# A change to a kernel

A Trainium2 kernel in raw Bass. Each change is traced through the code before it is run; then its result is given, and at the end why.

## The kernel

This version passes the check below.

~~~python
from contextlib import ExitStack
import concourse.bass as bass
from concourse import mybir
F32 = mybir.dt.float32
BF16 = mybir.dt.bfloat16
F16 = mybir.dt.float16
I32 = mybir.dt.int32
ALU = mybir.AluOpType
ACT = mybir.ActivationFunctionType
AX = mybir.AxisListType
P = 128
B = 1024
T = B // P
S = 16
D = 16
Q = S * D
F = 39
K = 16
H = D
R = 8
GF = P // (2 * R)
G = -(-F // GF)
W = GF * R
HI = 2 * GF
HP = H // 2
N1, N2 = 512, 256
M1, M2 = N1 // P, N2 // P
DC = 16
EPAD = Q + 2 * R
GA = 3
FIELDS_A = 10
LP = 125
LMAX = 10
T2 = T // 2
HB = T2 * P
def window_grid():
    width = S * K
    grid = []
    for g in range(G):
        fields = range(g * GF, min((g + 1) * GF, F))
        bounds = [(max(0, (width * i + width - 1) // F - R + 1), width * i // F) for i in fields]
        fits = [(q0, step) for q0 in range(bounds[0][0], bounds[0][1] + 1) for step in (6, 7)
                if all(lo <= q0 + 13 * (n // 2) + step * (n % 2) <= hi for n, (lo, hi) in enumerate(bounds))]
        grid.append(fits[0])
    return grid
GRID = window_grid()
assert GRID[GA][0] >= FIELDS_A * D - R and GRID[GA - 1][0] + 13 * 3 + 7 + R <= FIELDS_A * D
def small_tables(rows):
    return [(f, n // LP) for f, n in enumerate(rows) if n % LP == 0 and n <= LP * LMAX]
def tower(nc, ids, small_ids, tables, tab_small, x0, w_top1_z, w_top1_d, w_top2, dense_t, params, meets, consts,
          small, out):
    NS = len(small)
    AT = [sum(j for f, j in small[:n]) for n in range(NS + 1)]
    SLOTS = AT[NS]
    large = [f for f in range(S) if f not in [f for f, j in small]]
    large_a = [f for f in large if f < FIELDS_A]
    large_b = [f for f in large if f >= FIELDS_A]
    late = [[n for n in (2 * t, 2 * t + 1) if n < NS] for t in range(3)]
    assert sum(len(n) for n in late) == NS
    with ExitStack() as ctx:
        def sb(name, shape, dt=F32):
            return ctx.enter_context(nc.sbuf_tensor(name, shape, dt))
        def psum(name, shape, dt=F32):
            return ctx.enter_context(nc.psum_tensor(name, shape, dt))
        def sem(name):
            return ctx.enter_context(nc.semaphore(name))
        ids_sb = sb("ids_sb", [P, T, S], I32)
        cst = sb("cst", [P, P + K + 2 + SLOTS])
        ident = cst[:, 0:P]
        same_k = cst[:, P:P + K]
        of_h = cst[:, P + K:P + K + 2]
        slot_row = cst[:, P + K + 2:]
        meets_sb = sb("meets_sb", [P, G, D, W], BF16)
        params_sb = sb("params_sb", [P, G * K + 2 * H + 2 + M1 + 2 * M2])
        alpha_sb = params_sb[:, 0:G * K].rearrange("p (g k) -> p g k", k=K)
        w_sb = params_sb[:, G * K:G * K + 2 * H].rearrange("p (q h) -> p q h", h=H)
        hv_sb = params_sb[:, G * K + 2 * H:G * K + 2 * H + 2]
        b1_sb = params_sb[:, G * K + 2 * H + 2:][:, 0:M1]
        b2_sb = params_sb[:, G * K + 2 * H + 2 + M1:][:, 0:M2]
        w3_sb = params_sb[:, G * K + 2 * H + 2 + M1 + M2:]
        alpha_pad = sb("alpha_pad", [P, G, 3, 2 * P - K], BF16)
        alpha3 = alpha_pad[:, :, :, P - K:P]
        alpha_r = sb("alpha_r", [P, 2, G, K])
        wbd = sb("wbd", [P, 2, H, K])
        a1t_sb = sb("a1t_sb", [P, 2, 2, P])
        coef = sb("coef", [P, G, HP, 2, K])
        w1_sb = sb("w1_sb", [P, 2, N1])
        w1d_sb = sb("w1d_sb", [DC, N1])
        w2_sb = sb("w2_sb", [P, M1, N2])
        dense_sb = sb("dense_sb", [DC, B])
        tab_sb = sb("tab_sb", [LP, SLOTS, D])
        tab3 = sb("tab3", [LP, SLOTS, 3, D], BF16)
        tab_r = sb("tab_r", [LP, SLOTS, D])
        ids_bc = sb("ids_bc", [LP, NS, B], F16)
        onehot = sb("onehot", [LP, SLOTS, HB], BF16)
        x_rep = sb("x_rep", [P, 2, G, HP, P])
        e_sb = sb("e_sb", [P, T, EPAD])
        e_both = sb("e_both", [P, 2, G, R, 2, GF])
        early = sb("early", [P, max(G * HP * P, NS * B)])
        x_sb = early[:, 0:G * HP * P].rearrange("p (g c b) -> p g c b", g=G, c=HP)
        ids_wide = early[0:LP, 0:NS * B].bitcast(I32).rearrange("p (a n b) -> p a n b", a=2, n=NS)
        z_sb = sb("z_sb", [P, 2, 2, P])
        h1_sb = sb("h1_sb", [P, M1, P])
        h2_sb = sb("h2_sb", [P, M2, P])
        y_sb = sb("y_sb", [P, T])
        ea = [psum(f"ea{i}", [P, 4, P]) for i in range(2)]
        eb = [psum(f"eb{i}", [P, 4, P]) for i in range(2)]
        hp1 = [psum(f"hp1_{i}", [P, 4, P]) for i in range(2)]
        zp = psum("zp", [P, 4, P])
        hp2 = psum("hp2", [P, 4, P])
        h2_ps, y_ps = hp2[:, 0:M2, :], hp2[:, M2, 0:1]
        s_ids = sem("s_ids")
        s_cst = sem("s_cst")
        s_params = sem("s_params")
        s_meets = [sem(f"s_meets_{i}") for i in range(3)]
        s_small_ids = [sem(f"s_small_ids_{i}") for i in range(4)]
        s_tab = sem("s_tab")
        s_w1 = sem("s_w1")
        s_w2 = sem("s_w2")
        s_xa = [sem("s_xa_0"), sem("s_xa_1")]
        s_xb = [sem("s_xb_0"), sem("s_xb_1")]
        s_ea = [sem("s_ea_0"), sem("s_ea_1")]
        s_eb = [sem("s_eb_0"), sem("s_eb_1")]
        e_pad = sem("e_pad")
        ids_cast = sem("ids_cast")
        tab_step = sem("tab_step")
        tab_ready = sem("tab_ready")
        oh_ready = sem("oh_ready")
        oh_done = sem("oh_done")
        oh_taken = sem("oh_taken")
        split_step = sem("split_step")
        alpha_split = sem("alpha_split")
        wbd_ready = sem("wbd_ready")
        pad_ready = sem("pad_ready")
        a1t_done = sem("a1t_done")
        a1t_copied = sem("a1t_copied")
        coef_done = sem("coef_done")
        coef_ready = sem("coef_ready")
        wina_ready = sem("wina_ready")
        winb_ready = sem("winb_ready")
        eta_done = sem("eta_done")
        etb_done = sem("etb_done")
        x_ready = sem("x_ready")
        z_done = sem("z_done")
        z_ready = sem("z_ready")
        h1_done = sem("h1_done")
        h1_ready = sem("h1_ready")
        h2_done = sem("h2_done")
        h2_ready = sem("h2_ready")
        y_done = sem("y_done")
        y_ready = sem("y_ready")
        s_out = sem("s_out")
        def flat(bank):
            return bank.rearrange("p a b -> p (a b)")
        def a1t_bank(g):
            return [zp, hp2][g % 2][:, 0:2, 0:W]
        def coef_bank(g):
            return flat(ea[g % 2][:, 0:2, :])
        def oh_bank(half, n):
            bank = [eb, hp1][half][n % 2]
            return flat(bank[:])[:, 0:T2 * 3 * D].rearrange("p (t s d) -> p t s d", s=3, d=D)
        block = ctx.enter_context(nc.Block())
        @block.sync
        def _(sp):
            sp.dma_start(ids_sb[:], ids.rearrange("(p t) f -> p t f", t=T)).then_inc(s_ids, 16)
            def load_small_ids(half, ns, landed):
                sp.dma_start(ids_wide[:, half, ns, :],
                             small_ids[:, half, ns, :].broadcast_to([LP, ns.stop - ns.start, HB])).then_inc(landed, 16)
            def load_meets(n, gs):
                sp.dma_start(meets_sb[:, gs], meets[:, gs]).then_inc(s_meets[n], 16)
            load_small_ids(0, slice(0, 1), s_small_ids[0])
            sp.dma_start(params_sb[:], params).then_inc(s_params, 16)
            sp.dma_start(cst[:], consts).then_inc(s_cst, 16)
            load_meets(0, slice(0, 1))
            sp.dma_start(tab_sb[:], tab_small).then_inc(s_tab, 16)
            load_small_ids(0, slice(1, 3), s_small_ids[1])
            load_meets(1, slice(1, 3))
            load_small_ids(0, slice(3, NS), s_small_ids[2])
            load_meets(2, slice(3, G))
            load_small_ids(1, slice(0, NS), s_small_ids[3])
            def load_x0(t, slot, gs, landed):
                src = x0[bass.ds(t, 1), gs.start:gs.stop].rearrange("t g q n -> q (t g) n")
                for place in range(R):
                    sp.dma_start(x_rep[HI * place:HI * (place + 1), slot, gs.start:gs.stop, :, :]
                                 .rearrange("q g c b -> q g (c b)"), src).then_inc(landed, 16)
            load_x0(0, 0, range(GA), s_xa[0])
            load_x0(0, 0, range(GA, G), s_xb[0])
            sp.dma_start(w1_sb[:], w_top1_z.rearrange("(q p) n -> p q n", p=P)).then_inc(s_w1, 16)
            sp.dma_start(w1d_sb[:], w_top1_d).then_inc(s_w1, 16)
            sp.dma_start(dense_sb[:], dense_t).then_inc(s_w1, 16)
            sp.dma_start(w2_sb[:], w_top2.rearrange("(m p) n -> p m n", p=P)).then_inc(s_w2, 16)
            load_x0(1, 1, range(GA), s_xa[1])
            load_x0(1, 1, range(GA, G), s_xb[1])
            with sp.Fori(1, T // 2) as i:
                for slot in range(2):
                    sp.wait_ge(x_ready, (2 * i + slot - 2) * G + GA)
                    load_x0(2 * i + slot, slot, range(GA), s_xa[slot])
                    sp.wait_ge(x_ready, (2 * i + slot - 1) * G)
                    load_x0(2 * i + slot, slot, range(GA, G), s_xb[slot])
            sp.wait_ge(y_ready, T)
            sp.dma_start(out.rearrange("(p t) o -> p (t o)", t=T), y_sb[:]).then_inc(s_out, 16)
            sp.wait_ge(s_out, 16)
        @block.gpsimd
        def _(pool):
            nc.gpsimd.memset(e_sb[:, :, Q:], 0.0).then_inc(e_pad, 1)
            pool.wait_ge(s_ids, 16)
            for t in range(T):
                for s_e, fields in ((s_ea, large_a), (s_eb, large_b)):
                    if t >= 2:
                        pool.wait_ge(s_e[t % 2], 16 * len(fields) * (t // 2))
                    for f in fields:
                        pool.indirect_dma_start(e_sb[:, t, f * D:(f + 1) * D], None, tables[f],
                                                bass.IndirectOffsetOnAxis(ids_sb[:, t, f:f + 1], 0))\
                            .then_inc(s_e[t % 2], 16)
        @block.tensor
        def _(pe):
            def look_up(half, n):
                pe.wait_ge(oh_ready, half * NS + n + 1)
                if half == 0 and n >= 2:
                    pe.wait_ge(oh_taken, n - 1)
                for c in range(T2):
                    for j in range(AT[n], AT[n + 1]):
                        last = nc.tensor.matmul(oh_bank(half, n)[:, c, :, :], onehot[:, j, c * P:(c + 1) * P],
                                                tab3[:, j, :, :], start=(j == AT[n]), stop=(j == AT[n + 1] - 1))
                last.then_inc(oh_done, 1)
            def a1t(g):
                if g in (0, 1, 3):
                    pe.wait_ge(s_meets[(g + 1) // 2], 16)
                if g >= 2:
                    pe.wait_ge(a1t_copied, g - 1)
                for dh in range(2):
                    for d in range(D // 2):
                        for part in range(3):
                            first = dh == 0 and d == 0 and part == 0
                            last = nc.tensor.matmul(
                                a1t_bank(g)[:, dh, :], alpha_pad[:, g, part, P - K - K * d:2 * P - K - K * d],
                                meets_sb[:, g, dh * D // 2 + d, :], start=first,
                                stop=(d == D // 2 - 1 and part == 2), skip_group_check=True)
                last.then_inc(a1t_done, 1)
            def coefficients(g):
                pe.wait_ge(a1t_copied, g + 1)
                if g >= 2:
                    pe.wait_ge(coef_ready, g - 1)
                for dh in range(2):
                    last = nc.tensor.matmul(coef_bank(g), a1t_sb[:, g % 2, dh, :], wbd[:, dh, :, :],
                                            start=(dh == 0), stop=(dh == 1))
                last.then_inc(coef_done, 1)
            pe.wait_ge(alpha_split, 1)
            a1t(0)
            a1t(1)
            pe.wait_ge(wbd_ready, 1)
            pe.wait_ge(s_cst, 16)
            coefficients(0)
            a1t(2)
            coefficients(1)
            pe.wait_ge(tab_ready, 1)
            for n in range(NS):
                look_up(0, n)
                if n + 3 < G:
                    a1t(n + 3)
                if n + 2 < G:
                    coefficients(n + 2)
            pe.wait_ge(oh_taken, NS)
            def windows_a(t, slot):
                pe.wait_ge(wina_ready, t + 1)
                for g in range(GA):
                    last = nc.tensor.transpose(ea[slot][:, g, :],
                                               e_both[:, slot, g].rearrange("p r h i -> p (r h i)"), ident)
                last.then_inc(eta_done, 1)
            def windows_b(t, slot):
                pe.wait_ge(winb_ready, t + 1)
                for g in range(GA, G):
                    last = nc.tensor.transpose(eb[slot][:, g - GA, :],
                                               e_both[:, slot, g].rearrange("p r h i -> p (r h i)"), ident)
                last.then_inc(etb_done, 1)
            def z_sum(t, slot, g):
                pe.wait_ge(x_ready, t * G + g + 1)
                for pair in range(HP):
                    zh, c = pair // 4, pair % 4
                    last = nc.tensor.matmul(zp[32 * c:32 * c + 32, zh, :],
                                            coef[:, g, pair, :, :].rearrange("p h k -> p (h k)"),
                                            x_sb[:, g, pair, :],
                                            start=(g == 0 and zh == 0), stop=(g == G - 1), skip_group_check=True)
                last.then_inc(z_done, 1)
            def layer1(t, slot):
                for m in range(M1):
                    nc.tensor.matmul(hp1[m // 2][:, m % 2, :], w1d_sb[:, m * P:(m + 1) * P],
                                     dense_sb[:, bass.ds(t * P, P)], start=(m % 2 == 0), stop=False,
                                     skip_group_check=True)
                pe.wait_ge(z_ready, t + 1)
                for half in range(2):
                    for m in range(M1 // 2):
                        cols = slice((2 * half + m) * P, (2 * half + m + 1) * P)
                        for k in range(2):
                            last = nc.tensor.matmul(hp1[half][:, m, :], w1_sb[:, k, cols], z_sb[:, slot, k, :],
                                                    start=False, stop=(k == 1), skip_group_check=True)
                    last.then_inc(h1_done, 1)
            def layer2(t):
                for k in range(M1):
                    pe.wait_ge(h1_ready, M1 * t + k + 1)
                    for m in range(M2):
                        last = nc.tensor.matmul(h2_ps[:, m, :], w2_sb[:, k, m * P:(m + 1) * P], h1_sb[:, k, :],
                                                start=(k == 0 and m == 0), stop=(k == M1 - 1), skip_group_check=True)
                last.then_inc(h2_done, 1)
            def layer3(t):
                pe.wait_ge(h2_ready, t + 1)
                for k in range(M2):
                    last = nc.tensor.matmul(y_ps, h2_sb[:, k, :], w3_sb[:, k:k + 1],
                                            start=(k == 0), stop=(k == M2 - 1))
                last.then_inc(y_done, 1)
            def chunk(t, slot, first=False, last=False, looked_up=0):
                if not first:
                    if looked_up:
                        pe.wait_ge(oh_taken, looked_up)
                    layer1(t - 1, 1 - slot)
                windows_b(t, slot)
                z_sum(t, slot, 0)
                z_sum(t, slot, 1)
                if not first:
                    layer2(t - 1)
                lookups = late[t] if isinstance(t, int) and t < len(late) else []
                for n in lookups[0:1]:
                    look_up(1, n)
                z_sum(t, slot, 2)
                if not last:
                    windows_a(t + 1, 1 - slot)
                z_sum(t, slot, 3)
                for n in lookups[1:]:
                    look_up(1, n)
                if not first:
                    layer3(t - 1)
                z_sum(t, slot, 4)
            pe.wait_ge(coef_ready, G)
            windows_a(0, 0)
            pe.wait_ge(s_w1, 48)
            pe.wait_ge(s_w2, 16)
            chunk(0, 0, first=True)
            chunk(1, 1, looked_up=NS + late[0][-1] + 1)
            chunk(2, 0, looked_up=NS + late[1][-1] + 1)
            pe.wait_ge(oh_taken, 2 * NS)
            with pe.Fori(0, 2) as i:
                chunk(2 * i + 3, 1)
                chunk(2 * i + 4, 0)
            chunk(T - 1, 1, last=True)
            layer1(T - 1, 1)
            layer2(T - 1)
            layer3(T - 1)
        @block.vector
        def _(dve):
            steps = [0]
            def step(ins):
                steps[0] += 1
                ins.then_inc(split_step, 1)
                dve.wait_ge(split_step, steps[0])
            def make_onehots(half, n):
                dve.wait_ge(ids_cast, half * NS + n + 1)
                if half == 1:
                    dve.wait_ge(oh_done, n + 1)
                for j in range(AT[n], AT[n + 1]):
                    last = nc.vector.tensor_scalar(onehot[:, j, :], ids_bc[:, n, half * HB:(half + 1) * HB],
                                                   slot_row[0:LP, j:j + 1], None, ALU.is_equal)
                last.then_inc(oh_ready, 1)
            def take_rows(half, n):
                dve.wait_ge(oh_done, half * NS + n + 1)
                f = small[n][0]
                nc.vector.tensor_reduce(e_sb[:, T2 * half:T2 * (half + 1), f * D:(f + 1) * D],
                                        oh_bank(half, n).rearrange("p t s d -> p t d s"),
                                        AX.X, ALU.add).then_inc(oh_taken, 1)
            nc.vector.memset(alpha_pad[:], 0.0).then_inc(pad_ready, 1)
            dve.wait_ge(pad_ready, 1)
            dve.wait_ge(s_params, 16)
            step(nc.vector.tensor_copy(alpha3[:, :, 0, :], alpha_sb))
            step(nc.vector.tensor_tensor(alpha_r[:, 0], alpha_sb, alpha3[:, :, 0, :], ALU.subtract))
            step(nc.vector.tensor_copy(alpha3[:, :, 1, :], alpha_r[:, 0]))
            nc.vector.tensor_tensor(alpha3[:, :, 2, :], alpha_r[:, 0], alpha3[:, :, 1, :], ALU.subtract)\
              .then_inc(alpha_split, 1)
            dve.wait_ge(s_cst, 16)
            for dh in range(2):
                last = nc.vector.scalar_tensor_tensor(
                    out=wbd[:, dh, :, :], in0=w_sb[:, dh, :].unsqueeze(2).broadcast_to([P, H, K]),
                    scalar=hv_sb[:, dh:dh + 1], in1=same_k.unsqueeze(1).broadcast_to([P, H, K]),
                    op0=ALU.mult, op1=ALU.mult)
            last.then_inc(wbd_ready, 1)
            for n in range(NS):
                make_onehots(0, n)
                if n == 1:
                    dve.wait_ge(tab_step, 1)
                    nc.vector.tensor_tensor(tab_r[:], tab_sb[:], tab3[:, :, 0, :], ALU.subtract).then_inc(tab_step, 1)
                if n == 2:
                    dve.wait_ge(tab_step, 3)
                    nc.vector.tensor_tensor(tab3[:, :, 2, :], tab_r[:], tab3[:, :, 1, :], ALU.subtract)\
                      .then_inc(tab_ready, 1)
                if n >= 2:
                    take_rows(0, n - 2)
            take_rows(0, NS - 2)
            take_rows(0, NS - 1)
            def products(t, slot, uses, g):
                if isinstance(t, int) and t == 0 and g == 0:
                    dve.wait_ge(ids_cast, 2 * NS)
                if g == 0:
                    dve.wait_ge(s_xa[slot], 16 * R * (uses + 1))
                    dve.wait_ge(eta_done, t + 1)
                if g == GA:
                    dve.wait_ge(s_xb[slot], 16 * R * (uses + 1))
                    dve.wait_ge(etb_done, t + 1)
                if not (isinstance(t, int) and t == 0):
                    dve.wait_ge(z_done, (t - 1) * G + g + 1)
                window = ea[slot][:, g, :] if g < GA else eb[slot][:, g - GA, :]
                nc.vector.tensor_tensor(x_sb[:, g, :, :], x_rep[:, slot, g, :, :],
                                        window.unsqueeze(1).broadcast_to([P, HP, P]), ALU.mult).then_inc(x_ready, 1)
            for t in range(3):
                for g in range(G):
                    products(t, t % 2, t // 2, g)
                    if g % 2 == 0 and g // 2 < len(late[t]):
                        make_onehots(1, late[t][g // 2])
                    if g == GA:
                        take_rows(1, late[t][0])
                for n in late[t][1:]:
                    take_rows(1, n)
            with dve.Fori(0, 2) as i:
                for g in range(G):
                    products(2 * i + 3, 1, i + 1, g)
                for g in range(G):
                    products(2 * i + 4, 0, i + 2, g)
            for g in range(G):
                products(T - 1, 1, T // 2 - 1, g)
        @block.scalar
        def _(act):
            def cast_ids(half, n):
                nc.scalar.copy(ids_bc[:, n, half * HB:(half + 1) * HB], ids_wide[:, half, n, :]).then_inc(ids_cast, 1)
            def copy_a1t(g):
                act.wait_ge(a1t_done, g + 1)
                if g >= 2:
                    act.wait_ge(coef_done, g - 1)
                for dh in range(2):
                    last = nc.scalar.copy(
                        a1t_sb[:, g % 2, dh, :].rearrange("p (r h i) -> p r h i", h=2, i=GF),
                        a1t_bank(g)[:, dh, :].rearrange("p (r i) -> p r i", i=GF).unsqueeze(2).broadcast_to([P, R, 2, GF]))
                last.then_inc(a1t_copied, 1)
            def copy_coefficients(g):
                act.wait_ge(coef_done, g + 1)
                found = coef_bank(g).rearrange("p (c h k) -> p c h k", h=2, k=K)
                for h in range(2):
                    last = nc.scalar.activation(coef[:, g, :, h, :], found[:, :, h, :], ACT.Copy,
                                                scale=of_h[:, h:h + 1])
                last.then_inc(coef_ready, 1)
            def take_windows(t, slot, gs):
                for g in gs:
                    q0, stp = GRID[g]
                    base = e_sb[:, bass.ds(t, 1), q0:q0 + R]
                    src = bass.AP(tensor=base.tensor, offset=base.offset,
                                  ap=[base.ap[0], [1, R], [0, 2], [13, GF // 2], [stp, 2]])
                    last = nc.scalar.copy(e_both[:, slot, g].rearrange("p r h (j m) -> p r h j m", m=2), src)
                return last
            def windows_a(t, slot, uses):
                act.wait_ge(s_ea[slot], 16 * len(large_a) * (uses + 1))
                if not (isinstance(t, int) and t < 2):
                    act.wait_ge(eta_done, t - 1)
                take_windows(t, slot, range(GA)).then_inc(wina_ready, 1)
            def windows_b(t, slot, uses):
                act.wait_ge(s_eb[slot], 16 * len(large_b) * (uses + 1))
                if not (isinstance(t, int) and t < 2):
                    act.wait_ge(etb_done, t - 1)
                take_windows(t, slot, range(GA, G)).then_inc(winb_ready, 1)
            def copy_z(t, slot):
                act.wait_ge(z_done, (t + 1) * G)
                nc.scalar.copy(z_sb[:, slot, :, :], zp[:, 0:2, :]).then_inc(z_ready, 1)
            def relu1(t):
                for m in range(M1):
                    act.wait_ge(h1_done, 2 * t + 1 + m // 2)
                    nc.scalar.activation(h1_sb[:, m, :], hp1[m // 2][:, m % 2, :], ACT.Relu,
                                         bias=b1_sb[:, m:m + 1]).then_inc(h1_ready, 1)
            def relu2(t):
                act.wait_ge(h2_done, t + 1)
                for m in range(M2):
                    last = nc.scalar.activation(h2_sb[:, m, :], h2_ps[:, m, :], ACT.Relu, bias=b2_sb[:, m:m + 1])
                last.then_inc(h2_ready, 1)
            def copy_y(t):
                act.wait_ge(y_done, t + 1)
                nc.scalar.copy(y_sb[:, bass.ds(t, 1)], y_ps).then_inc(y_ready, 1)
            def chunk(t, slot, uses, first=False, last=False, late_rows=False):
                windows_b(t, slot, uses)
                if not first:
                    relu1(t - 1)
                if late_rows:
                    act.wait_ge(oh_taken, 2 * NS)
                if not last:
                    windows_a(t + 1, 1 - slot, uses + slot)
                if not first:
                    relu2(t - 1)
                    copy_y(t - 1)
                copy_z(t, slot)
            act.wait_ge(s_small_ids[0], 16)
            cast_ids(0, 0)
            act.wait_ge(s_tab, 16)
            nc.scalar.copy(tab3[:, :, 0, :], tab_sb[:]).then_inc(tab_step, 1)
            act.wait_ge(s_small_ids[1], 16)
            cast_ids(0, 1)
            cast_ids(0, 2)
            act.wait_ge(s_cst, 16)
            copy_a1t(0)
            act.wait_ge(s_small_ids[2], 16)
            cast_ids(0, 3)
            act.wait_ge(tab_step, 2)
            nc.scalar.copy(tab3[:, :, 1, :], tab_r[:]).then_inc(tab_step, 1)
            copy_a1t(1)
            copy_coefficients(0)
            for n in range(4, NS):
                cast_ids(0, n)
            for g in range(2, G):
                copy_a1t(g)
                copy_coefficients(g - 1)
            copy_coefficients(G - 1)
            act.wait_ge(s_small_ids[3], 16)
            for n in range(NS):
                cast_ids(1, n)
            act.wait_ge(e_pad, 1)
            act.wait_ge(oh_taken, NS)
            windows_a(0, 0, 0)
            chunk(0, 0, 0, first=True)
            chunk(1, 1, 0)
            chunk(2, 0, 1)
            with act.Fori(0, 2) as i:
                chunk(2 * i + 3, 1, i + 1, late_rows=True)
                chunk(2 * i + 4, 0, i + 2)
            chunk(T - 1, 1, T // 2 - 1, last=True)
            relu1(T - 1)
            relu2(T - 1)
            copy_y(T - 1)
def kernel(**inputs):
    import numpy as np
    import ml_dtypes
    import concourse.bacc as bacc
    from concourse.bass_utils import run_bass_kernel_spmd as run
    nc = bacc.Bacc("TRN2", target_bir_lowering=False, num_devices=1)
    arrays = {}
    def give(name, a):
        a = np.ascontiguousarray(a)
        arrays["in_" + name] = a
        return nc.dram_tensor("in_" + name, a.shape, mybir.dt.from_np(a.dtype), kind="ExternalInput").ap()
    dense = np.asarray(inputs["dense_ctx"])
    w_top1 = np.asarray(inputs["W_top1"])
    ids = give("ids", inputs["ids"])
    tables = [give(f"tbl_{f}", inputs[f"tbl_{f}"]) for f in range(S)]
    x0_rows = np.zeros((B, G * GF, H), np.float32)
    x0_rows[:, 0:F] = np.asarray(inputs["r_x0"])
    x0 = give("r_x0", x0_rows.reshape(P, T, G, GF, HP, 2).transpose(1, 2, 5, 3, 4, 0).reshape(T, G, HI, HP * P))
    w_top1_z = give("w_top1_z", w_top1[0:K * H].reshape(K, H, N1).transpose(1, 0, 2).reshape(K * H, N1))
    w_top1_d = give("w_top1_d", w_top1[K * H:])
    w_top2 = give("w_top2", inputs["W_top2"])
    dense_t = give("dense_t", dense.reshape(P, T, DC).transpose(2, 1, 0).reshape(DC, B))
    alpha_rows = np.zeros((G * P, K), np.float32)
    alpha_rows[0:S * F] = np.asarray(inputs["L0_rec_alpha"])
    params = give("params", np.concatenate(
        [alpha_rows.reshape(G, P, K).transpose(1, 0, 2).reshape(P, G * K),
         np.asarray(inputs["L0_rec_w"]).transpose(2, 0, 1).reshape(2, P, H).transpose(1, 0, 2).reshape(P, 2 * H),
         np.asarray(inputs["L0_rec_hv"])[:, :, 0].T.reshape(2, P).T,
         np.asarray(inputs["b_top1"]).reshape(M1, P).T,
         np.asarray(inputs["b_top2"]).reshape(M2, P).T,
         np.asarray(inputs["W_top3"]).reshape(M2, P).T], axis=1))
    small = small_tables([inputs[f"tbl_{f}"].shape[0] for f in range(S)])
    tab_small = give("tab_small", np.concatenate([np.asarray(inputs[f"tbl_{f}"]).reshape(LP, j, D) for f, j in small],
                                                 axis=1))
    ids_small = np.asarray(inputs["ids"])[:, [f for f, j in small]]
    small_ids = give("small_ids", ids_small.reshape(P, 2, T2, len(small)).transpose(1, 3, 2, 0)
                     .reshape(1, 2, len(small), HB))
    starts = np.array([q0 + 13 * (m // 2) + step * (m % 2) for q0, step in GRID for m in range(GF)])
    n = np.arange(P)[:, None, None, None, None]
    g = np.arange(G)[None, :, None, None, None]
    d = np.arange(D)[None, None, :, None, None]
    i = np.arange(GF)[None, None, None, None, :]
    r = np.arange(R)[None, None, None, :, None]
    field = g * GF + i
    flat = D * (g * P + n) + d
    meet = (n // S == i) & (field < F) & (flat // F == starts[field] + r)
    meets = give("meets", meet.reshape(P, G, D, W).astype(ml_dtypes.bfloat16))
    p = np.arange(P)[:, None]
    of_h = p % HI // GF == np.arange(2)[None, :]
    rows = [p * j + np.arange(j)[None, :] for f, j in small]
    consts = give("consts", np.concatenate(
        [np.eye(P), p % K == np.arange(K)[None, :], of_h] + rows, axis=1).astype(np.float32))
    out = nc.dram_tensor("out_y", (B, 1), F32, kind="ExternalOutput").ap()
    tower(nc, ids, small_ids, tables, tab_small, x0, w_top1_z, w_top1_d, w_top2, dense_t, params, meets, consts,
          small, out)
    result = run(nc, [arrays], core_ids=[0])
    return result.results[0]["out_y"]
~~~

## The check

Each version is built for the chip and then run in the instruction-level simulator with its race detector on. The run must end, and the outputs must be finite and agree with the reference within bounds. A version can fail by a data race, a semaphore race, a deadlock, NaN or inf, wrong values, a read of memory that it has not written, or a refusal by the build. The simulator fills memory that was never written with NaN and refuses most reads of bytes that still belong to an earlier tile.

## Change 1, to the kernel above

~~~diff
--- before.py
+++ after.py
@@ -55,8 +55,14 @@
     large = [f for f in range(S) if f not in [f for f, j in small]]
     large_a = [f for f in large if f < FIELDS_A]
     large_b = [f for f in large if f >= FIELDS_A]
-    late = [[n for n in (2 * t, 2 * t + 1) if n < NS] for t in range(3)]
-    assert sum(len(n) for n in late) == NS
+    NA = len([f for f, j in small if f < FIELDS_A])
+    late = [[n] for n in range(NA, NS)]
+    assert len(late) <= 3
+    oh_at = [2 * AT[n] for n in range(NA + 1)]
+    for n in range(NA + 1, NS):
+        oh_at.append(AT[n] - AT[NA + 1])
+    assert AT[NS] - AT[NA + 1] <= 2 * AT[1]
+    OH_SLOTS = 2 * AT[NA] + small[NA][1]
     with ExitStack() as ctx:
         def sb(name, shape, dt=F32):
             return ctx.enter_context(nc.sbuf_tensor(name, shape, dt))
@@ -80,7 +86,7 @@
         w3_sb = params_sb[:, G * K + 2 * H + 2 + M1 + M2:]
         alpha_pad = sb("alpha_pad", [P, G, 3, 2 * P - K], BF16)
         alpha3 = alpha_pad[:, :, :, P - K:P]
-        alpha_r = sb("alpha_r", [P, 2, G, K])
+        alpha_r = sb("alpha_r", [P, G, K])
         wbd = sb("wbd", [P, 2, H, K])
         a1t_sb = sb("a1t_sb", [P, 2, 2, P])
         coef = sb("coef", [P, G, HP, 2, K])
@@ -88,17 +94,17 @@
         w1d_sb = sb("w1d_sb", [DC, N1])
         w2_sb = sb("w2_sb", [P, M1, N2])
         dense_sb = sb("dense_sb", [DC, B])
-        tab_sb = sb("tab_sb", [LP, SLOTS, D])
         tab3 = sb("tab3", [LP, SLOTS, 3, D], BF16)
-        tab_r = sb("tab_r", [LP, SLOTS, D])
         ids_bc = sb("ids_bc", [LP, NS, B], F16)
-        onehot = sb("onehot", [LP, SLOTS, HB], BF16)
+        onehot = sb("onehot", [LP, OH_SLOTS, HB], BF16)
         x_rep = sb("x_rep", [P, 2, G, HP, P])
+        tab_sb, tab_r = [x_rep[0:LP, 1, g].rearrange("p c b -> p (c b)")[:, 0:SLOTS * D]
+                         .rearrange("p (j d) -> p j d", d=D) for g in range(2)]
         e_sb = sb("e_sb", [P, T, EPAD])
         e_both = sb("e_both", [P, 2, G, R, 2, GF])
         early = sb("early", [P, max(G * HP * P, NS * B)])
         x_sb = early[:, 0:G * HP * P].rearrange("p (g c b) -> p g c b", g=G, c=HP)
-        ids_wide = early[0:LP, 0:NS * B].bitcast(I32).rearrange("p (a n b) -> p a n b", a=2, n=NS)
+        ids_wide = early[0:LP, 0:NS * B].bitcast(I32).rearrange("p (n b) -> p n b", n=NS)
         z_sb = sb("z_sb", [P, 2, 2, P])
         h1_sb = sb("h1_sb", [P, M1, P])
         h2_sb = sb("h2_sb", [P, M2, P])
@@ -113,7 +119,7 @@
         s_cst = sem("s_cst")
         s_params = sem("s_params")
         s_meets = [sem(f"s_meets_{i}") for i in range(3)]
-        s_small_ids = [sem(f"s_small_ids_{i}") for i in range(4)]
+        s_small_ids = [sem(f"s_small_ids_{i}") for i in range(3)]
         s_tab = sem("s_tab")
         s_w1 = sem("s_w1")
         s_w2 = sem("s_w2")
@@ -156,28 +162,37 @@
             return [zp, hp2][g % 2][:, 0:2, 0:W]
         def coef_bank(g):
             return flat(ea[g % 2][:, 0:2, :])
-        def oh_bank(half, n):
-            bank = [eb, hp1][half][n % 2]
-            return flat(bank[:])[:, 0:T2 * 3 * D].rearrange("p (t s d) -> p t s d", s=3, d=D)
+        def batch_part(n, late_part):
+            return slice(0, T) if n < NA else slice(T2, T) if late_part else slice(0, T2)
+        def oh_of(n, late_part, j):
+            if n < NA:
+                at = oh_at[n] + 2 * (j - AT[n])
+                return onehot[:, at:at + 2, :].rearrange("p a b -> p (a b)")
+            return onehot[:, oh_at[n] + j - AT[n], :]
+        def oh_bank(n, late_part):
+            chunks = batch_part(n, late_part)
+            bank = hp1[0] if late_part else eb[n % 2]
+            return flat(bank[:])[:, 0:(chunks.stop - chunks.start) * 3 * D].rearrange("p (t s d) -> p t s d", s=3, d=D)
+        def lookup_at(n, late_part):
+            return NS + n - NA if late_part else n
         block = ctx.enter_context(nc.Block())
         @block.sync
         def _(sp):
             sp.dma_start(ids_sb[:], ids.rearrange("(p t) f -> p t f", t=T)).then_inc(s_ids, 16)
-            def load_small_ids(half, ns, landed):
-                sp.dma_start(ids_wide[:, half, ns, :],
-                             small_ids[:, half, ns, :].broadcast_to([LP, ns.stop - ns.start, HB])).then_inc(landed, 16)
+            def load_small_ids(ns, landed):
+                sp.dma_start(ids_wide[:, ns, :],
+                             small_ids[:, ns, :].broadcast_to([LP, ns.stop - ns.start, B])).then_inc(landed, 16)
             def load_meets(n, gs):
                 sp.dma_start(meets_sb[:, gs], meets[:, gs]).then_inc(s_meets[n], 16)
-            load_small_ids(0, slice(0, 1), s_small_ids[0])
+            load_small_ids(slice(0, 1), s_small_ids[0])
             sp.dma_start(params_sb[:], params).then_inc(s_params, 16)
             sp.dma_start(cst[:], consts).then_inc(s_cst, 16)
             load_meets(0, slice(0, 1))
-            sp.dma_start(tab_sb[:], tab_small).then_inc(s_tab, 16)
-            load_small_ids(0, slice(1, 3), s_small_ids[1])
+            sp.dma_start(tab_sb, tab_small).then_inc(s_tab, 16)
+            load_small_ids(slice(1, NA), s_small_ids[1])
             load_meets(1, slice(1, 3))
-            load_small_ids(0, slice(3, NS), s_small_ids[2])
+            load_small_ids(slice(NA, NS), s_small_ids[2])
             load_meets(2, slice(3, G))
-            load_small_ids(1, slice(0, NS), s_small_ids[3])
             def load_x0(t, slot, gs, landed):
                 src = x0[bass.ds(t, 1), gs.start:gs.stop].rearrange("t g q n -> q (t g) n")
                 for place in range(R):
@@ -189,6 +204,7 @@
             sp.dma_start(w1d_sb[:], w_top1_d).then_inc(s_w1, 16)
             sp.dma_start(dense_sb[:], dense_t).then_inc(s_w1, 16)
             sp.dma_start(w2_sb[:], w_top2.rearrange("(m p) n -> p m n", p=P)).then_inc(s_w2, 16)
+            sp.wait_ge(tab_ready, 1)
             load_x0(1, 1, range(GA), s_xa[1])
             load_x0(1, 1, range(GA, G), s_xb[1])
             with sp.Fori(1, T // 2) as i:
@@ -214,13 +230,15 @@
                             .then_inc(s_e[t % 2], 16)
         @block.tensor
         def _(pe):
-            def look_up(half, n):
-                pe.wait_ge(oh_ready, half * NS + n + 1)
-                if half == 0 and n >= 2:
+            def look_up(n, late_part):
+                pe.wait_ge(oh_ready, lookup_at(n, late_part) + 1)
+                if not late_part and n >= 2:
                     pe.wait_ge(oh_taken, n - 1)
-                for c in range(T2):
+                chunks = batch_part(n, late_part)
+                for c in range(chunks.stop - chunks.start):
                     for j in range(AT[n], AT[n + 1]):
-                        last = nc.tensor.matmul(oh_bank(half, n)[:, c, :, :], onehot[:, j, c * P:(c + 1) * P],
+                        last = nc.tensor.matmul(oh_bank(n, late_part)[:, c, :, :],
+                                                oh_of(n, late_part, j)[:, c * P:(c + 1) * P],
                                                 tab3[:, j, :, :], start=(j == AT[n]), stop=(j == AT[n + 1] - 1))
                 last.then_inc(oh_done, 1)
             def a1t(g):
@@ -253,14 +271,15 @@
             coefficients(0)
             a1t(2)
             coefficients(1)
+            coefficients(2)
             pe.wait_ge(tab_ready, 1)
-            for n in range(NS):
-                look_up(0, n)
-                if n + 3 < G:
-                    a1t(n + 3)
-                if n + 2 < G:
-                    coefficients(n + 2)
-            pe.wait_ge(oh_taken, NS)
+            look_up(0, False)
+            a1t(3)
+            look_up(1, False)
+            coefficients(3)
+            a1t(4)
+            look_up(2, False)
+            coefficients(4)
             def windows_a(t, slot):
                 pe.wait_ge(wina_ready, t + 1)
                 for g in range(GA):
@@ -308,36 +327,40 @@
                     last = nc.tensor.matmul(y_ps, h2_sb[:, k, :], w3_sb[:, k:k + 1],
                                             start=(k == 0), stop=(k == M2 - 1))
                 last.then_inc(y_done, 1)
-            def chunk(t, slot, first=False, last=False, looked_up=0):
+            def chunk(t, slot, first=False, last=False):
                 if not first:
-                    if looked_up:
-                        pe.wait_ge(oh_taken, looked_up)
+                    if isinstance(t, int) and 1 <= t <= len(late):
+                        pe.wait_ge(oh_taken, NS + sum(len(n) for n in late[:t]))
                     layer1(t - 1, 1 - slot)
-                windows_b(t, slot)
-                z_sum(t, slot, 0)
+                if first:
+                    for n in range(NA, NS):
+                        look_up(n, False)
+                    z_sum(t, slot, 0)
+                    pe.wait_ge(oh_taken, NS)
+                    windows_b(t, slot)
+                else:
+                    windows_b(t, slot)
+                    z_sum(t, slot, 0)
                 z_sum(t, slot, 1)
                 if not first:
                     layer2(t - 1)
-                lookups = late[t] if isinstance(t, int) and t < len(late) else []
-                for n in lookups[0:1]:
-                    look_up(1, n)
                 z_sum(t, slot, 2)
                 if not last:
                     windows_a(t + 1, 1 - slot)
                 z_sum(t, slot, 3)
-                for n in lookups[1:]:
-                    look_up(1, n)
+                if isinstance(t, int) and t < len(late):
+                    for n in late[t]:
+                        look_up(n, True)
                 if not first:
                     layer3(t - 1)
                 z_sum(t, slot, 4)
             pe.wait_ge(coef_ready, G)
             windows_a(0, 0)
+            chunk(0, 0, first=True)
             pe.wait_ge(s_w1, 48)
             pe.wait_ge(s_w2, 16)
-            chunk(0, 0, first=True)
-            chunk(1, 1, looked_up=NS + late[0][-1] + 1)
-            chunk(2, 0, looked_up=NS + late[1][-1] + 1)
-            pe.wait_ge(oh_taken, 2 * NS)
+            chunk(1, 1)
+            chunk(2, 0)
             with pe.Fori(0, 2) as i:
                 chunk(2 * i + 3, 1)
                 chunk(2 * i + 4, 0)
@@ -352,27 +375,30 @@
                 steps[0] += 1
                 ins.then_inc(split_step, 1)
                 dve.wait_ge(split_step, steps[0])
-            def make_onehots(half, n):
-                dve.wait_ge(ids_cast, half * NS + n + 1)
-                if half == 1:
+            def make_onehots(n, late_part):
+                dve.wait_ge(ids_cast, n + 1)
+                if late_part:
                     dve.wait_ge(oh_done, n + 1)
+                elif n > NA:
+                    dve.wait_ge(oh_done, 1)
+                chunks = batch_part(n, late_part)
                 for j in range(AT[n], AT[n + 1]):
-                    last = nc.vector.tensor_scalar(onehot[:, j, :], ids_bc[:, n, half * HB:(half + 1) * HB],
+                    last = nc.vector.tensor_scalar(oh_of(n, late_part, j), ids_bc[:, n, chunks.start * P:chunks.stop * P],
                                                    slot_row[0:LP, j:j + 1], None, ALU.is_equal)
                 last.then_inc(oh_ready, 1)
-            def take_rows(half, n):
-                dve.wait_ge(oh_done, half * NS + n + 1)
+            def take_rows(n, late_part):
+                dve.wait_ge(oh_done, lookup_at(n, late_part) + 1)
                 f = small[n][0]
-                nc.vector.tensor_reduce(e_sb[:, T2 * half:T2 * (half + 1), f * D:(f + 1) * D],
-                                        oh_bank(half, n).rearrange("p t s d -> p t d s"),
+                nc.vector.tensor_reduce(e_sb[:, batch_part(n, late_part), f * D:(f + 1) * D],
+                                        oh_bank(n, late_part).rearrange("p t s d -> p t d s"),
                                         AX.X, ALU.add).then_inc(oh_taken, 1)
             nc.vector.memset(alpha_pad[:], 0.0).then_inc(pad_ready, 1)
             dve.wait_ge(pad_ready, 1)
             dve.wait_ge(s_params, 16)
             step(nc.vector.tensor_copy(alpha3[:, :, 0, :], alpha_sb))
-            step(nc.vector.tensor_tensor(alpha_r[:, 0], alpha_sb, alpha3[:, :, 0, :], ALU.subtract))
-            step(nc.vector.tensor_copy(alpha3[:, :, 1, :], alpha_r[:, 0]))
-            nc.vector.tensor_tensor(alpha3[:, :, 2, :], alpha_r[:, 0], alpha3[:, :, 1, :], ALU.subtract)\
+            step(nc.vector.tensor_tensor(alpha_r[:], alpha_sb, alpha3[:, :, 0, :], ALU.subtract))
+            step(nc.vector.tensor_copy(alpha3[:, :, 1, :], alpha_r[:]))
+            nc.vector.tensor_tensor(alpha3[:, :, 2, :], alpha_r[:], alpha3[:, :, 1, :], ALU.subtract)\
               .then_inc(alpha_split, 1)
             dve.wait_ge(s_cst, 16)
             for dh in range(2):
@@ -381,22 +407,24 @@
                     scalar=hv_sb[:, dh:dh + 1], in1=same_k.unsqueeze(1).broadcast_to([P, H, K]),
                     op0=ALU.mult, op1=ALU.mult)
             last.then_inc(wbd_ready, 1)
-            for n in range(NS):
-                make_onehots(0, n)
-                if n == 1:
-                    dve.wait_ge(tab_step, 1)
-                    nc.vector.tensor_tensor(tab_r[:], tab_sb[:], tab3[:, :, 0, :], ALU.subtract).then_inc(tab_step, 1)
-                if n == 2:
-                    dve.wait_ge(tab_step, 3)
-                    nc.vector.tensor_tensor(tab3[:, :, 2, :], tab_r[:], tab3[:, :, 1, :], ALU.subtract)\
-                      .then_inc(tab_ready, 1)
-                if n >= 2:
-                    take_rows(0, n - 2)
-            take_rows(0, NS - 2)
-            take_rows(0, NS - 1)
+            make_onehots(0, False)
+            dve.wait_ge(tab_step, 1)
+            nc.vector.tensor_tensor(tab_r, tab_sb, tab3[:, :, 0, :], ALU.subtract).then_inc(tab_step, 1)
+            make_onehots(1, False)
+            dve.wait_ge(tab_step, 3)
+            nc.vector.tensor_tensor(tab3[:, :, 2, :], tab_r, tab3[:, :, 1, :], ALU.subtract).then_inc(tab_ready, 1)
+            make_onehots(2, False)
+            take_rows(0, False)
+            take_rows(1, False)
+            make_onehots(3, False)
+            take_rows(2, False)
+            make_onehots(4, False)
+            take_rows(3, False)
+            make_onehots(5, False)
+            take_rows(4, False)
             def products(t, slot, uses, g):
                 if isinstance(t, int) and t == 0 and g == 0:
-                    dve.wait_ge(ids_cast, 2 * NS)
+                    dve.wait_ge(ids_cast, NS)
                 if g == 0:
                     dve.wait_ge(s_xa[slot], 16 * R * (uses + 1))
                     dve.wait_ge(eta_done, t + 1)
@@ -411,12 +439,13 @@
             for t in range(3):
                 for g in range(G):
                     products(t, t % 2, t // 2, g)
-                    if g % 2 == 0 and g // 2 < len(late[t]):
-                        make_onehots(1, late[t][g // 2])
-                    if g == GA:
-                        take_rows(1, late[t][0])
-                for n in late[t][1:]:
-                    take_rows(1, n)
+                    if t == 0 and g == 0:
+                        take_rows(5, False)
+                    if g == 2:
+                        for n in late[t]:
+                            make_onehots(n, True)
+                for n in late[t]:
+                    take_rows(n, True)
             with dve.Fori(0, 2) as i:
                 for g in range(G):
                     products(2 * i + 3, 1, i + 1, g)
@@ -426,8 +455,8 @@
                 products(T - 1, 1, T // 2 - 1, g)
         @block.scalar
         def _(act):
-            def cast_ids(half, n):
-                nc.scalar.copy(ids_bc[:, n, half * HB:(half + 1) * HB], ids_wide[:, half, n, :]).then_inc(ids_cast, 1)
+            def cast_ids(n):
+                nc.scalar.copy(ids_bc[:, n, :], ids_wide[:, n, :]).then_inc(ids_cast, 1)
             def copy_a1t(g):
                 act.wait_ge(a1t_done, g + 1)
                 if g >= 2:
@@ -478,12 +507,10 @@
             def copy_y(t):
                 act.wait_ge(y_done, t + 1)
                 nc.scalar.copy(y_sb[:, bass.ds(t, 1)], y_ps).then_inc(y_ready, 1)
-            def chunk(t, slot, uses, first=False, last=False, late_rows=False):
+            def chunk(t, slot, uses, first=False, last=False):
                 windows_b(t, slot, uses)
                 if not first:
                     relu1(t - 1)
-                if late_rows:
-                    act.wait_ge(oh_taken, 2 * NS)
                 if not last:
                     windows_a(t + 1, 1 - slot, uses + slot)
                 if not first:
@@ -491,37 +518,39 @@
                     copy_y(t - 1)
                 copy_z(t, slot)
             act.wait_ge(s_small_ids[0], 16)
-            cast_ids(0, 0)
+            cast_ids(0)
             act.wait_ge(s_tab, 16)
-            nc.scalar.copy(tab3[:, :, 0, :], tab_sb[:]).then_inc(tab_step, 1)
+            nc.scalar.copy(tab3[:, :, 0, :], tab_sb).then_inc(tab_step, 1)
             act.wait_ge(s_small_ids[1], 16)
-            cast_ids(0, 1)
-            cast_ids(0, 2)
+            cast_ids(1)
             act.wait_ge(s_cst, 16)
             copy_a1t(0)
+            act.wait_ge(tab_step, 2)
+            nc.scalar.copy(tab3[:, :, 1, :], tab_r).then_inc(tab_step, 1)
+            copy_a1t(1)
+            cast_ids(2)
+            copy_coefficients(0)
+            copy_a1t(2)
+            copy_coefficients(1)
             act.wait_ge(s_small_ids[2], 16)
-            cast_ids(0, 3)
-            act.wait_ge(tab_step, 2)
-            nc.scalar.copy(tab3[:, :, 1, :], tab_r[:]).then_inc(tab_step, 1)
-            copy_a1t(1)
-            copy_coefficients(0)
-            for n in range(4, NS):
-                cast_ids(0, n)
-            for g in range(2, G):
-                copy_a1t(g)
-                copy_coefficients(g - 1)
-            copy_coefficients(G - 1)
-            act.wait_ge(s_small_ids[3], 16)
-            for n in range(NS):
-                cast_ids(1, n)
+            cast_ids(3)
+            copy_coefficients(2)
+            cast_ids(4)
+            copy_a1t(3)
+            copy_coefficients(3)
+            cast_ids(5)
+            copy_a1t(4)
+            copy_coefficients(4)
             act.wait_ge(e_pad, 1)
+            act.wait_ge(oh_taken, NA)
+            windows_a(0, 0, 0)
             act.wait_ge(oh_taken, NS)
-            windows_a(0, 0, 0)
             chunk(0, 0, 0, first=True)
             chunk(1, 1, 0)
             chunk(2, 0, 1)
             with act.Fori(0, 2) as i:
-                chunk(2 * i + 3, 1, i + 1, late_rows=True)
+                chunk(2 * i + 3, 1, i + 1)
+                act.wait_ge(oh_taken, 2 * NS - NA)
                 chunk(2 * i + 4, 0, i + 2)
             chunk(T - 1, 1, T // 2 - 1, last=True)
             relu1(T - 1)
@@ -562,8 +591,7 @@
     tab_small = give("tab_small", np.concatenate([np.asarray(inputs[f"tbl_{f}"]).reshape(LP, j, D) for f, j in small],
                                                  axis=1))
     ids_small = np.asarray(inputs["ids"])[:, [f for f, j in small]]
-    small_ids = give("small_ids", ids_small.reshape(P, 2, T2, len(small)).transpose(1, 3, 2, 0)
-                     .reshape(1, 2, len(small), HB))
+    small_ids = give("small_ids", ids_small.reshape(P, T, len(small)).transpose(2, 1, 0).reshape(1, len(small), B))
     starts = np.array([q0 + 13 * (m // 2) + step * (m % 2) for q0, step in GRID for m in range(GF)])
     n = np.arange(P)[:, None, None, None, None]
     g = np.arange(G)[None, :, None, None, None]
~~~

### Trace

1. Hunks in order.
- Head: `NA`, one late lookup per chunk (`late = [[n] for n in range(NA, NS)]`), `oh_at`, `OH_SLOTS`.
- Buffers: `alpha_r` loses a dimension; `onehot` resized; `tab_sb`/`tab_r` become views of `x_rep[.., 1, 0..1]`; `ids_wide` becomes `[n, b]`.
- Semaphores: three `s_small_ids`.
- Helpers: `oh_bank` gives `eb[n % 2]` for early lookups and `hp1[0]` for every late one.
- SP: three id loads; `tab_ready` wait before slot 1 of `x_rep` is loaded.
- PE: setup interleaving rewritten; lookups NA..NS-1 move into chunk 0; the `oh_taken` waits become a test inside `chunk`; the wait `2 * NS` before the loop is removed; `s_w1`/`s_w2` waits move after chunk 0.
- DVE: reordered setup; `take_rows(5, False)` after product (0,0); late one-hots at g == 2, late takes after each t.
- ACT: reordered casts; `windows_a(0)` waits `oh_taken` NA; `late_rows` replaced by a wait `2 * NS - NA` inside the loop.
- Host: `small_ids` layout `[1, NS, B]`.

2. Counts. DVE names lookups 0 to 5, and PE names 0, 1, 2 and then `range(NA, NS)`. The code is consistent with NS = 6, NA = 3, `late = [[3],[4],[5]]`. The table sizes are not printed, so the assert `AT[NS] - AT[NA + 1] <= 2 * AT[1]` cannot be evaluated here.

3. One-hot slots. Lookups 0 to 2 use `2*AT[n]` onward, two slots per j, which is B columns; lookup 3 starts at `2*AT[3]`, and `OH_SLOTS` ends just after it. Lookups 4 and 5 start at 0 and `AT[5]-AT[4]`, inside lookup 0's slots. Is lookup 0 finished reading? `elif n > NA: dve.wait_ge(oh_done, 1)` closes it. A late one-hot overwrites the early one of the same n after `oh_done >= n+1`.

4. Table views over `x_rep` slot 1. Readers of `tab_sb` are ACT's copy and DVE's subtract; readers of `tab_r` are ACT's second copy (`tab_step` to 3) and DVE's last subtract, which waits `tab_step` 3 and increments `tab_ready`. ACT's second copy itself waited `tab_step` 2, so the subtract on `tab_sb` is finished. `sp.wait_ge(tab_ready, 1)` therefore covers all readers before slot 1 is written. Until then SP only loads slot 0.

5. Setup liveness. PE's `coefficients(2)` needs `a1t_copied` 3 and `coef_ready` 1. ACT reaches `copy_a1t(2)` after `tab_step` 2, which DVE gives after `make_onehots(0)` and ACT's own first copy. ACT's `copy_coefficients(2)` needs `coef_done` 3, and PE issues that before waiting `tab_ready`. DVE's `tab_step` 3 comes from ACT before `copy_a1t(1)`. `coefficients(3)` needs `a1t_copied` 4, given after `cast_ids(4)`; `coefficients(4)` needs 5, and ACT's `copy_a1t(4)` needs only `coef_done` 3. No cycle.
PSUM: `a1t(3)` in hp2 waits 2 copies, `a1t(4)` in zp waits 3; `coefficients(4)` in `ea[0]` waits `coef_ready` 3. Each is the previous user's reader.

6. Chunk 0. `windows_a(0,0)` on PE waits `wina_ready`; ACT waits `oh_taken` 3, given by takes 0, 1, 2, all of whose rows cover every T. Takes 3 to 5 write columns at or above 160, and the assert on `GRID[GA - 1]` keeps `windows_a` at or below 160. Lookups 3, 4, 5 go to `eb[1]`, `eb[0]`, `eb[1]`, each waiting `oh_taken >= n-1`, that is the take of lookup n-2. DVE then takes 3 and 4, makes product (0,0) (`ids_cast` 6, `eta_done` 1), and takes 5. PE does `z_sum(0)`, waits `oh_taken` 6, and then writes `eb[0]` in `windows_b`. ACT waits 6 as well. This is live and ordered. The product writes over `ids_wide` after all six casts.

7. Batch halves on ACT. Late takes write t = 4..7 for fields 10 and above. `windows_b(3)` reads t = 3. `windows_a(4)` reads fields below 10 only, whose small-table rows are complete since setup. `windows_b(4)` follows `act.wait_ge(oh_taken, 2 * NS - NA)` = 9 = 6 early + 3 late takes. The value is reachable, and the order holds.

8. Bank `hp1[0]`, now shared by all late lookups and by layer1's m = 0, 1. Does each `layer1` wait for the take of the late lookup before it?
- Chunk 0: `look_up(3, True)` after z_sum 3 fills `hp1[0]`.
- Chunk 1: t = 1 is an int, so PE waits `oh_taken >= 6 + 1 = 7`, then `layer1(0)`. Ordered. `layer2(0)` waits `h1_ready` 4, so ACT has read `hp1` before `look_up(4, True)`.
- Chunk 2: wait 6 + 2 = 8, `layer1(1)`, then `layer2(1)` waits `h1_ready` 8, then `look_up(5, True)` into `hp1[0]`, `oh_done` 9.
- Chunk 3: called as `chunk(2 * i + 3, 1)` within `pe.Fori(0, 2)`. Here t is an expression on a loop register, not a Python int; the code uses `isinstance(t, int)` throughout to tell those cases apart. `if isinstance(t, int) and 1 <= t <= len(late)` admits 3 by its bound but is false by its type, so no wait for 9 is emitted. The removed `pe.wait_ge(oh_taken, 2 * NS)` before the loop was what stood there.

9. Could something else order `take_rows(5, True)` before `layer1(2)`? After `look_up(5, True)` PE does `layer3(1)` (waits `h2_ready`, from ACT) and `z_sum(2, 0, 4)` (waits `x_ready` 15). DVE issues product (2,4), which raises `x_ready` to 15, and only afterwards `for n in late[t]: take_rows(n, True)`. So `x_ready` 15 precedes the take. `layer1(2)` starts with the `w1d_sb` matmuls into `hp1[0]`, `start=(m % 2 == 0)`, before its `z_ready` wait. ACT's wait for 9 comes after `windows_a(4)` and is not on any path into these matmuls: `windows_b(3)` and `copy_z(2)` do not see `oh_taken` 9. Nothing orders DVE's read of `hp1[0]` with PE's write. The Trainium skill's PSUM page says a TensorE write and a VectorE read of one bank and quadrant are not arbitrated and must be guarded with a semaphore by bank.

10. Remaining places. `layer1(0)` first needs `w1` in chunk 1, and the moved `s_w1`/`s_w2` waits precede it. `early`-lookup output is at most 8*48 = 384 fp32 words, inside one 512-word bank. The host transpose gives column t*128 + p, matching the chunk slices.

11. Weighing. Setup, slot reuse and aliasing close. The unguarded pair, DVE's `take_rows(5, True)` reading `hp1[0]` against PE's `layer1(2)` in the loop's first trip, has no semaphore path on any schedule. By timing the read may well land first with right values, but a detector of unordered accesses should report it. The forecast is a data race on a PSUM bank.

Verdict before the run: it fails with a data race (chance of passing: 5 in 100).

### Result

The version failed with a data race.

~~~text
PsumBankConflict: PSUM bank conflict (core 0): PE WRITE(hp1_0) and the earlier DVE READ(hp1_0) both use PSUM bank 4, partitions 0-31, and nothing orders them: the earlier instruction is DVE instruction #115 and engine PE is only synchronized with DVE instructions through #114.
Prior Instruction I-1881 : DVE TensorReduce wait:S[oh_done]>=9 out=[dt.float32@e_sb_set+1328:[[2176, 128], [272, 4], [1, 16]]] in=[dt.float32@hp1_0_set:[[512, 128], [48, 4], [1, 16], [16, 3]]] op=AluOpType.add axis=AxisListType.X  update:S[oh_taken]++1
Current Instruction I-1387 :  PE Matmult out=[dt.float32@hp1_0_set:[[512, 128], [1, 128]]] in=[dt.float32@dense_sb_set:R[PE_tmp_1385][[1024, 16], [1, 128]], dt.float32@w1d_sb_set:[[512, 16], [1, 128]]] start_tensor_calc=True stop_tensor_calc=False tile_size=(32, 128) tile_position=(0, 0) 
~~~

## Why change 1 failed

Another version passed the same check. Against the failing version:

~~~diff
--- before.py
+++ after.py
@@ -329,7 +329,7 @@
                 last.then_inc(y_done, 1)
             def chunk(t, slot, first=False, last=False):
                 if not first:
-                    if isinstance(t, int) and 1 <= t <= len(late):
+                    if isinstance(t, int) and t < len(late):
                         pe.wait_ge(oh_taken, NS + sum(len(n) for n in late[:t]))
                     layer1(t - 1, 1 - slot)
                 if first:
@@ -361,6 +361,7 @@
             pe.wait_ge(s_w2, 16)
             chunk(1, 1)
             chunk(2, 0)
+            pe.wait_ge(oh_taken, 2 * NS - NA)
             with pe.Fori(0, 2) as i:
                 chunk(2 * i + 3, 1)
                 chunk(2 * i + 4, 0)
~~~

The pair is DVE's `take_rows(5, True)` reading `hp1[0]` and the first matmul of `layer1(2)` writing it, the matmul on `w1d_sb` and `dense_sb`. The message shows both. The DVE TensorReduce waits `oh_done` >= 9, which is `lookup_at(5, True) + 1` = 6 + 5 - 3 + 1. PE is synchronized only through DVE #114, and the read is #115.

In `chunk(2, 0)` PE issues `look_up(5, True)`, `layer3(1)` and `z_sum(2, 0, 4)`, which waits `x_ready` 15. DVE raises that in product (2, 4), before its take. Then `chunk(2 * i + 3, 1)` has a loop expression for t, so `isinstance(t, int)` is false and no `oh_taken` wait is emitted, although the bound `t <= len(late)` would admit 3. `layer1` opens with `w1d_sb` matmuls before its `z_ready` wait.

In the first kernel `pe.wait_ge(oh_taken, 2 * NS)` stood before the loop; change 1 removed it. The repair puts `pe.wait_ge(oh_taken, 2 * NS - NA)` = 9 there: six early and three late takes. It is a true cure.

The rule is from the skill page on PSUM: TensorE writing a bank and quadrant while VectorE reads it is not arbitrated and raises `PSUM_COLLISION`. A chip is exposed too, with an error or wrong rows, if the two overlap (not run).

The trace in hindsight. The forecast was right, by the right cause. Steps 8 and 9 decided it: the type test fails for t = 3, and `x_ready` 15 precedes the take; both match the printed pair.

Step 5 has one false statement: "`copy_a1t(4)` needs only `coef_done` 3". It also waits `a1t_done` 5, from `act.wait_ge(a1t_done, g + 1)`. PE issues `a1t(4)` before `coefficients(4)`, so the conclusion of no cycle stands.

Step 2 inferred NS = 6 and NA = 3 from the lookups, the table sizes being left out; the wait `oh_done` >= 9 agrees. The assert it left open held, since the program was built. Step 11's remark that the read may land first agrees with the message, which names the DVE read as the earlier one; whether the values were right is not shown.

To carry over. When a wait is folded into a helper under `isinstance(t, int)`, check the first trip of the loop that calls the helper with a register expression, because a wait that stood before the loop may have no replacement. When a PSUM bank is given to a new user, look for a semaphore between its last reader and the next TensorE write.
